# A change to a kernel

A Trainium2 kernel in Tile. Each change is traced through the code before it is run; then its result is given, and at the end why.

## The kernel

This version passes the check below. Lines that stand in the diff are not repeated here, as marked.

~~~python
# ... lines 1 to 24 stand in the diff
@with_exitstack
def tile_two_layers(ctx: ExitStack, tc: tile.TileContext, a: dict, out: bass.AP):
    nc = tc.nc
    x = a["x"]
    B, S, D = x.shape
    TE = a["cond_2048"].shape[1]
# ... lines 31 to 49 stand in the diff
    nc.gpsimd.memset(minus_half, -0.5)
    def load_x(b):
        xt = work.tile([P, NT, D], F32, name="xt", bufs=3)
# ... lines 53 to 156 stand in the diff
        add_h = const.tile([P, NC, B], F32, name=f"add_h{i}")
        for c in range(NC):
            e_ps = bank()
            for s in range(2):
# ... lines 161 to 174 stand in the diff
                add[:, c], scale, col(f"ln{i}y_b", c), shift, ALU.mult, ALU.add
            )
# ... lines 177 to 182 stand in the diff
            st = small.tile([P, 6], F32, name=f"st{i}", tag="st")
# ... lines 184 to 196 stand in the diff
        ps = bank()
        for c in range(NC):
            for t in range(NT):
                nc.tensor.transpose(ps[:, ds(c * S + t * P, P)], src[:, t, ts(c, P)], ident)
        return ps.rearrange("p (c n) -> p c n", c=NC)
    def layer_input(src, i):
# ... lines 203 to 463 stand in the diff
                next(s)
            except StopIteration:
                running.remove(s)
        turn += 1
_INS = [
    "x", "cond_2048", "mask_BxSx1_fk1", "mask_BxS_ff1",
    "L0_cond_ln_w", "L0_cond_ln_b", "L0_cond_Wq", "L0_cond_bq", "L0_cond_Wk", "L0_cond_bk",
    "L0_cond_Wv", "L0_cond_bv", "L0_cond_W_emb", "L0_cond_b_emb", "L0_cond_ln2_w", "L0_cond_ln2_b",
    "L0_cond_W_out", "L0_cond_b_out",
    "L1_cond_norm_w", "L1_cond_norm_b", "L1_cond_q_w", "L1_cond_q_b", "L1_cond_k_w", "L1_cond_k_b",
    "L1_cond_v_w", "L1_cond_v_b", "L1_cond_emb_w", "L1_cond_emb_b", "L1_cond_sb_norm_w",
    "L1_cond_sb_norm_b", "L1_cond_out_w", "L1_cond_out_b",
]
_OUTS = [((32, 256, 256), "float32")]
def kernel(**inputs):
    import numpy as _np
    import concourse.bacc as _bacc
    import concourse.tile as _tile
    from concourse import mybir as _mybir
    from concourse.bass_utils import run_bass_kernel_spmd as _run
    nc = _bacc.Bacc("TRN2", target_bir_lowering=False, num_devices=1)
    arrays, args = {}, {}
    for name in _INS:
        arr = _np.ascontiguousarray(inputs[name])
        arrays[f"in_{name}_dram"] = arr
        args[name] = nc.dram_tensor(
            f"in_{name}_dram", arr.shape, _mybir.dt.from_np(arr.dtype), kind="ExternalInput"
        ).ap()
    shape, dtype = _OUTS[0]
    out = nc.dram_tensor("out_0_dram", shape, _mybir.dt.from_np(_np.dtype(dtype)), kind="ExternalOutput").ap()
    with _tile.TileContext(nc) as tc:
        tile_two_layers(tc, args, out)
    r = _run(nc, [arrays], core_ids=[0])
    return r.results[0]["out_0_dram"]
~~~

## The check

Each version is built for the chip and then run in the instruction-level simulator with its race detector on. The run must end, and the outputs must be finite and agree with the reference within bounds. A version can fail by a data race, a semaphore race, a deadlock, NaN or inf, wrong values, a read of memory that it has not written, or a refusal by the build. The simulator fills memory that was never written with NaN and refuses most reads of bytes that still belong to an earlier tile. Tile gives a tile its slot at its first write; tiles of one tag take their slots in the order in which the code first writes them, while other ready work may be reordered; a deadlock over slots is found when the kernel is built.

## Change 1, to the kernel above

~~~diff
--- before.py
+++ after.py
@@ -1,24 +1,27 @@
 from contextlib import ExitStack
 import concourse.bass as bass
 import concourse.tile as tile
-from concourse import mybir
+from concourse import bass_isa, mybir
 from concourse.bass import ds, ts
-from concourse.masks import make_block_diagonal, make_identity
+from concourse.masks import make_identity
 from concourse._compat import with_exitstack
 F32 = mybir.dt.float32
+F32R = mybir.dt.float32r
 AF = mybir.ActivationFunctionType
 ALU = mybir.AluOpType
 AX = mybir.AxisListType
 P = 128
 EPS = 1e-5
 MASKED = -1000000.0
-LAG = 7
+LAG = 11
 _VECTORS = [
-    ("ln0_w", 2), ("ln0_b", 2), ("ln0y_w", 2), ("ln0y_b", 2), ("emb0_b", 4),
-    ("ln1_w", 2), ("ln1_b", 2), ("ln1y_w", 2), ("ln1y_b", 2), ("emb1_b", 4),
+    ("ln0_w", "L0_cond_ln_w", 2), ("ln0_b", "L0_cond_ln_b", 2),
+    ("ln0y_w", "L0_cond_ln2_w", 2), ("ln0y_b", "L0_cond_ln2_b", 2), ("emb0_b", "L0_cond_b_emb", 4),
+    ("ln1_w", "L1_cond_norm_w", 2), ("ln1_b", "L1_cond_norm_b", 2),
+    ("ln1y_w", "L1_cond_sb_norm_w", 2), ("ln1y_b", "L1_cond_sb_norm_b", 2), ("emb1_b", "L1_cond_emb_b", 4),
 ]
-_ROW, _at = {"q1_b": 0}, 4
-for _name, _rows in _VECTORS:
+_ROW, _at = {}, 0
+for _name, _, _rows in _VECTORS:
     _ROW[_name] = _at
     _at += _rows
 NROW = _at
@@ -31,19 +34,25 @@
     NT = S // P
     NC = D // P
     NK = TE // P
+    NTOK = B * S // P
+    H1 = 16
     NG = 4
-    NTOK = B * S // P
+    NSLOT = 8
+    MASK_ROWS = slice(3, P, 32)
+    MAX_ROWS = slice(7, P, 32)
     const = ctx.enter_context(tc.tile_pool(name="const", bufs=1))
     work = ctx.enter_context(tc.tile_pool(name="work", bufs=2))
     small = ctx.enter_context(tc.tile_pool(name="small", bufs=4))
+    dram = ctx.enter_context(tc.tile_pool(name="dram", bufs=1, space=bass.MemoryType.DRAM))
     psum = ctx.enter_context(tc.tile_pool(name="psum", bufs=8, space=bass.MemoryType.PSUM))
-    def bank():
-        return psum.tile([P, 512], F32, tag="bank", name="bank")
+    def bank(dtype=F32):
+        return psum.tile([P, 512], dtype, tag="bank", name="bank")
+    def f(ap):
+        return ap.bitcast(F32)
     ident = const.tile([P, P], F32, name="ident")
     make_identity(nc, ident)
-    blocks = const.tile([P, P], F32, name="blocks")
-    make_block_diagonal(nc, blocks, 32)
-    block_ones = blocks.rearrange("p (j l) -> p j l", l=32)[:, :, 0]
+    ident_r = const.tile([P, P], F32R, name="ident_r")
+    nc.vector.tensor_copy(ident_r, ident)
     ones = const.tile([1, P], F32, name="ones")
     nc.gpsimd.memset(ones, 1.0)
     minus_half = const.tile([P, NT], F32, name="minus_half")
@@ -53,104 +62,101 @@
         nc.sync.dma_start(xt, x[b].rearrange("(t p) d -> p t d", p=P))
         return xt
     x_first = load_x(0)
-    m_rows = const.tile([NTOK, 2, P], F32, name="m_rows")
-    nc.sync.dma_start(m_rows[:, 0, :], a["mask_BxSx1_fk1"].rearrange("b (t p) o -> (b t) (p o)", p=P))
-    nc.sync.dma_start(m_rows[:, 1, :], a["mask_BxS_ff1"].rearrange("b (t p) -> (b t) p", p=P))
     rows = const.tile([NROW, P], F32, name="rows")
-    nc.vector.memset(rows, 0.0)
-    nc.vector.memset(rows[0:4, :].rearrange("g (j l) -> g j l", l=32)[:, :, 17], 1.0)
-    nc.sync.dma_start(
-        rows[0:4, :].rearrange("g (j l) -> g j l", l=32)[:, :, 0:16],
-        a["L1_cond_q_b"].rearrange("(g j l) -> g j l", j=4, l=16),
-    )
-    for name, arg in (
-        ("ln0_w", "L0_cond_ln_w"), ("ln0_b", "L0_cond_ln_b"),
-        ("ln0y_w", "L0_cond_ln2_w"), ("ln0y_b", "L0_cond_ln2_b"), ("emb0_b", "L0_cond_b_emb"),
-        ("ln1_w", "L1_cond_norm_w"), ("ln1_b", "L1_cond_norm_b"),
-        ("ln1y_w", "L1_cond_sb_norm_w"), ("ln1y_b", "L1_cond_sb_norm_b"), ("emb1_b", "L1_cond_emb_b"),
-    ):
-        n = a[arg].shape[0] // P
+    for name, arg, n in _VECTORS:
         nc.sync.dma_start(rows[_ROW[name] : _ROW[name] + n, :], a[arg].rearrange("(r p) -> r p", p=P))
-    def load_w(dst, arg):
-        nc.sync.dma_start(dst, a[arg].rearrange("(k p) n -> p k n", p=P))
-    wqv0 = const.tile([P, NC, 2 * D], F32, name="wqv0")
-    load_w(wqv0[:, :, 0:D], "L0_cond_Wq")
-    load_w(wqv0[:, :, D : 2 * D], "L0_cond_Wv")
-    wk0 = const.tile([P, NC, D], F32, name="wk0")
-    load_w(wk0, "L0_cond_Wk")
-    bqv0 = const.tile([1, 2 * D], F32, name="bqv0")
-    nc.sync.dma_start(bqv0[:, 0:D], a["L0_cond_bq"].rearrange("(o n) -> o n", o=1))
-    nc.sync.dma_start(bqv0[:, D : 2 * D], a["L0_cond_bv"].rearrange("(o n) -> o n", o=1))
-    kb0 = const.tile([2, D], F32, name="kb0")
-    nc.vector.memset(kb0, 1.0)
-    nc.sync.dma_start(kb0[1:2, :], a["L0_cond_bk"].rearrange("(o n) -> o n", o=1))
-    cond = work.tile([B, TE], F32, name="cond", tag="p1")
-    nc.sync.dma_start(cond, a["cond_2048"])
-    wemb = [const.tile([P, NK, 2 * D], F32, name=f"wemb{i}") for i in range(2)]
-    load_w(wemb[0], "L0_cond_W_emb")
-    wout = [const.tile([P, NC, D], F32, name=f"wout{i}") for i in range(2)]
-    load_w(wout[0], "L0_cond_W_out")
-    bout = const.tile([P, 2, D], F32, name="bout")
-    for i, arg in enumerate(("L0_cond_b_out", "L1_cond_out_b")):
-        nc.sync.dma_start(bout[:, i, :], a[arg].partition_broadcast(P))
-    wqk1 = [work.tile([P, NC, D], F32, name=f"w{n}", tag="p0") for n in range(2)]
-    load_w(wqk1[0], "L1_cond_q_w")
-    load_w(wqk1[1], "L1_cond_k_w")
-    wv1 = const.tile([P, NC, D], F32, name="wv1")
-    load_w(wv1, "L1_cond_v_w")
-    bv1 = const.tile([1, D], F32, name="bv1")
-    nc.sync.dma_start(bv1, a["L1_cond_v_b"].rearrange("(o n) -> o n", o=1))
-    load_w(wemb[1], "L1_cond_emb_w")
-    load_w(wout[1], "L1_cond_out_w")
-    kb1 = const.tile([2, NG, 4, 32], F32, name="kb1")
-    nc.vector.memset(kb1, 0.0)
-    nc.vector.memset(kb1[:, :, :, 16], 1.0)
-    nc.vector.memset(kb1[0:1, :, :, 16], 0.0)
-    nc.vector.memset(kb1[0:1, :, :, 17], 1.0)
-    nc.sync.dma_start(
-        kb1[1:2, :, :, :].rearrange("o g j l -> o (g j) l")[:, :, 0:16],
-        a["L1_cond_k_b"].rearrange("(o h l) -> o h l", o=1, l=16),
-    )
-    for w in wout:
-        nc.gpsimd.tensor_scalar(w, w, 0.5, None, ALU.mult)
-    wqk1p = const.tile([P, NC, 2, NG * 4, 32], F32, name="wqk1p")
-    nc.gpsimd.memset(wqk1p, 0.0)
-    for n in range(2):
-        for k in range(NC):
-            nc.gpsimd.tensor_copy(
-                wqk1p[:, k, n, :, 0:16], wqk1[n][:, k].rearrange("p (h l) -> p h l", l=16)
-            )
     cols_ps = bank()
     nc.tensor.transpose(cols_ps[:, 0:NROW], rows, ident[:NROW, :NROW])
     cols = const.tile([P, NROW], F32, name="cols")
     nc.vector.tensor_copy(cols, cols_ps[:, 0:NROW])
     def col(name, i=0):
         return cols[:, _ROW[name] + i : _ROW[name] + i + 1]
+    turn_of = [0]
+    def spare(shape, name):
+        turn_of[0] += 1
+        return work.tile(shape, F32, name=name, tag=f"p{turn_of[0] % 4}")
+    def load_w(*args):
+        ws = []
+        for arg in args:
+            w = spare([P, NC, D], "w_raw")
+            nc.sync.dma_start(w, a[arg].rearrange("(k p) n -> p k n", p=P))
+            ws.append(w)
+        return ws
+    def parts(name, ws, engine):
+        n = D * len(ws)
+        hi = const.tile([P, NC, n], F32R, name=f"{name}_hi")
+        lo = const.tile([P, NC, n], F32R, name=f"{name}_lo")
+        for i, w in enumerate(ws):
+            engine.tensor_copy(hi[:, :, ts(i, D)], w)
+            engine.tensor_tensor(lo[:, :, ts(i, D)], w, f(hi[:, :, ts(i, D)]), ALU.subtract)
+        return hi, lo
+    def scaled(ws, name):
+        for w in ws:
+            for k in range(NC):
+                nc.vector.tensor_scalar(w[:, k], w[:, k], col(name, k), None, ALU.mult)
+    def lnb_rep(i):
+        rep = small.tile([P, NC, P], F32, name=f"lnb{i}", tag="lnb", bufs=1)
+        for k in range(NC):
+            nc.vector.tensor_copy(rep[:, k], col(f"ln{i}_b", k).to_broadcast([P, P]))
+        return rep
+    def bias_rows(name, ws, rep, args):
+        n = D * len(args)
+        bc = const.tile([P, n], F32, name=name)
+        for i, arg in enumerate(args):
+            b_row = small.tile([1, D], F32, name="b_row", bufs=1)
+            nc.sync.dma_start(b_row, a[arg].rearrange("(o n) -> o n", o=1))
+            ps = bank()
+            for k in range(NC):
+                nc.tensor.matmul(ps[:, 0:D], rep[:, k], ws[i][:, k], start=(k == 0), stop=False)
+            nc.tensor.matmul(ps[:, 0:D], ones, b_row, start=False, stop=True)
+            nc.vector.tensor_copy(bc[:, ts(i, D)], ps[:, 0:D])
+        return bc
+    rep0 = lnb_rep(0)
+    w_raw = load_w("L0_cond_Wq", "L0_cond_Wv", "L0_cond_Wk")
+    bqvk0 = bias_rows("bqvk0", w_raw, rep0, ("L0_cond_bq", "L0_cond_bv", "L0_cond_bk"))
+    scaled(w_raw, "ln0_w")
+    w0 = parts("w0", w_raw, nc.vector)
+    wout, bout = [], const.tile([P, 2, D], F32, name="bout")
+    def load_out(i, w_arg, b_arg):
+        w = load_w(w_arg)
+        nc.gpsimd.tensor_scalar(w[0], w[0], 0.5, 0.0, ALU.mult, ALU.add)
+        wout.append(parts(f"wout{i}", w, nc.vector))
+        nc.sync.dma_start(bout[:, i, :], a[b_arg].partition_broadcast(P))
+    m_rows = const.tile([NTOK, 2, P], F32, name="m_rows")
+    nc.sync.dma_start(m_rows[:, 0, :], a["mask_BxSx1_fk1"].rearrange("b (t p) o -> (b t) (p o)", p=P))
+    nc.sync.dma_start(m_rows[:, 1, :], a["mask_BxS_ff1"].rearrange("b (t p) -> (b t) p", p=P))
     mcol_ps = bank()
     for i in range(2):
         nc.tensor.transpose(mcol_ps[:, i * NTOK : (i + 1) * NTOK], m_rows[:, i, :], ident[:NTOK, :NTOK])
     mcol = const.tile([P, 2, NTOK], F32, name="mcol")
     nc.vector.tensor_copy(mcol.rearrange("p i n -> p (i n)"), mcol_ps[:, 0 : 2 * NTOK])
-    m_terms = const.tile([NTOK, 2, P], F32, name="m_terms")
-    nc.vector.tensor_scalar(m_terms, m_rows, -1.0, 1.0, ALU.mult, ALU.add)
+    tcol = const.tile([P, NTOK], F32, name="tcol")
+    nc.vector.tensor_scalar(tcol, mcol[:, 0], -1.0, 1.0, ALU.mult, ALU.add)
+    nc.vector.tensor_scalar(tcol, tcol, MASKED, None, ALU.mult)
+    m_terms = work.tile([NTOK, P], F32, name="m_terms", bufs=1)
+    nc.vector.tensor_scalar(m_terms, m_rows[:, 1], -1.0, 1.0, ALU.mult, ALU.add)
     nc.vector.tensor_scalar(m_terms, m_terms, MASKED, None, ALU.mult)
-    def load_terms(b):
-        terms = small.tile([2, NT, 2, P], F32, name="terms", bufs=3)
-        nc.gpsimd.memset(terms, 1.0)
-        for t in range(NT):
-            nc.sync.dma_start(terms[0:1, t], m_terms[b * NT + t : b * NT + t + 1])
-        return terms
-    cond_t = work.tile([B, TE], F32, name="cond_t", tag="p1")
+    t_parts = work.tile([NTOK, 2, P], F32R, name="t_parts", bufs=1)
+    nc.vector.tensor_copy(t_parts[:, 0], m_terms)
+    nc.vector.tensor_tensor(t_parts[:, 1], m_terms, f(t_parts[:, 0]), ALU.subtract)
+    t_dram = dram.tile([2, 2, NTOK, P], F32, name="t_dram")
+    for w in range(2):
+        nc.sync.dma_start(t_dram[w].rearrange("i n p -> n i p"), f(t_parts))
+    cond = spare([B, TE], "cond")
+    nc.sync.dma_start(cond, a["cond_2048"])
+    cond_t = spare([B, TE], "cond_t")
     nc.scalar.activation(cond_t, cond, AF.Tanh, scale=0.5)
-    cond_s = work.tile([B, TE], F32, name="cond_s", tag="p2")
-    nc.vector.scalar_tensor_tensor(cond_s, cond_t, 1.0, cond, ALU.add, ALU.mult)
-    nc.vector.tensor_scalar(cond_s, cond_s, 0.5, None, ALU.mult)
+    nc.vector.scalar_tensor_tensor(cond_t, cond_t, 1.0, cond, ALU.add, ALU.mult)
+    nc.vector.tensor_scalar(cond_t, cond_t, 0.5, None, ALU.mult)
     condT_ps = bank()
     for k in range(NK):
-        nc.tensor.transpose(condT_ps[:, k * B : (k + 1) * B], cond_s[:, ts(k, P)], ident[:B, :B])
+        nc.tensor.transpose(condT_ps[:, k * B : (k + 1) * B], cond_t[:, ts(k, P)], ident[:B, :B])
     condT = const.tile([P, NK, B], F32, name="condT")
     nc.vector.tensor_copy(condT.rearrange("p k b -> p (k b)"), condT_ps[:, 0 : NK * B])
-    def modulation(i):
+    def modulation(i, w_arg):
+        wemb = [spare([P, 2 * D], "wemb") for _ in range(NK)]
+        for k in range(NK):
+            nc.sync.dma_start(wemb[k], a[w_arg][ts(k, P), :])
         mul = const.tile([P, NC, B], F32, name=f"mul{i}")
         add = const.tile([P, NC, B], F32, name=f"add{i}")
         mul_h = const.tile([P, NC, B], F32, name=f"mul_h{i}")
@@ -161,14 +167,14 @@
                 for k in range(NK):
                     nc.tensor.matmul(
                         e_ps[:, s * B : (s + 1) * B],
-                        wemb[i][:, k, ts(s * NC + c, P)],
+                        wemb[k][:, ts(s * NC + c, P)],
                         condT[:, k, :],
                         start=(k == 0),
                         stop=(k == NK - 1),
                     )
-            scale = small.tile([P, B], F32, name="scale")
+            scale = small.tile([P, B], F32, name="scale", bufs=2)
             nc.vector.tensor_scalar(scale, e_ps[:, 0:B], col(f"emb{i}_b", c), 1.0, ALU.add, ALU.add)
-            shift = small.tile([P, B], F32, name="shift")
+            shift = small.tile([P, B], F32, name="shift", bufs=2)
             nc.vector.tensor_scalar(shift, e_ps[:, B : 2 * B], col(f"emb{i}_b", NC + c), None, ALU.add)
             nc.vector.tensor_scalar(mul[:, c], scale, col(f"ln{i}y_w", c), None, ALU.mult)
             nc.vector.scalar_tensor_tensor(
@@ -177,6 +183,38 @@
         nc.vector.tensor_scalar(mul_h, mul, 0.5, None, ALU.mult)
         nc.vector.tensor_scalar(add_h, add, 0.5, None, ALU.mult)
         return mul, add, mul_h, add_h
+    def by_row(ap):
+        return ap.rearrange("p (u w r) -> p w r u", w=2, r=16)
+    def layer1_weights():
+        w_raw = load_w("L1_cond_q_w", "L1_cond_k_w", "L1_cond_v_w")
+        for n in range(2):
+            w = spare([P, NC, D], "w_perm")
+            for k in range(NC):
+                for c in range(NC):
+                    nc.gpsimd.tensor_scalar(
+                        w[:, k, ts(c, P)].rearrange("p (w r u) -> p w r u", w=2, u=4), by_row(w_raw[n][:, k, ts(c, P)]),
+                        1.0, 0.0, ALU.mult, ALU.add,
+                    )
+            w_raw[n] = w
+        b_rows = const.tile([4, 2, P], F32, name="b_rows")
+        for n, arg in enumerate(("L1_cond_q_b", "L1_cond_k_b")):
+            nc.sync.dma_start(b_rows[2 * n : 2 * n + 2, 0], a[arg].rearrange("(c p) -> c p", p=P))
+        nc.vector.tensor_copy(
+            b_rows[:, 1].rearrange("p (w r u) -> p w r u", w=2, u=4), by_row(b_rows[:, 0])
+        )
+        qk_bias = const.tile([P, 4], F32, name="qk_bias")
+        b_ps = bank()
+        for n in range(4):
+            for k in range(NC):
+                nc.tensor.matmul(
+                    b_ps[:, n : n + 1], w_raw[n // NC][:, k, ts(n % NC, P)], col("ln1_b", k), start=(k == 0), stop=(k == NC - 1)
+                )
+        nc.tensor.transpose(b_ps[:, 4:8], b_rows[:, 1], ident[:4, :4])
+        nc.vector.tensor_copy(qk_bias, b_ps[:, 0:4])
+        nc.vector.tensor_tensor(qk_bias, b_ps[:, 4:8], qk_bias, ALU.add)
+        bv1 = bias_rows("bv1", w_raw[2:], lnb_rep(1), ("L1_cond_v_b",))
+        scaled(w_raw, "ln1_w")
+        return parts("w1", w_raw, nc.vector), qk_bias, bv1
     def normalized(src, i):
         mv = small.tile([P, NT, 2], F32, name=f"mv{i}", tag="mv")
         for t in range(NT):
@@ -184,13 +222,15 @@
             nc.vector.bn_stats(st, src[:, t, :])
             nc.vector.bn_aggr(mv[:, t, :], st)
         ve = small.tile([P, NT], F32, name=f"ve{i}", tag="ve")
-        nc.gpsimd.tensor_scalar(ve, mv[:, :, 1], EPS, None, ALU.add)
+        nc.gpsimd.tensor_scalar(ve, mv[:, :, 1], 1.0, EPS, ALU.mult, ALU.add)
         rstd = small.tile([P, NT], F32, name=f"rstd{i}", tag="rstd")
         nc.gpsimd.tensor_tensor(rstd, ve, minus_half, ALU.pow)
-        dst = work.tile([P, NT, D], F32, name=f"nrm{i}", tag="nrm", bufs=4)
-        for t in range(NT):
-            nc.vector.tensor_scalar(
-                dst[:, t, :], src[:, t, :], mv[:, t, 0:1], rstd[:, t : t + 1], ALU.subtract, ALU.mult
+        off = small.tile([P, NT], F32, name=f"off{i}", tag="off")
+        nc.vector.scalar_tensor_tensor(off, mv[:, :, 0], -1.0, rstd, ALU.mult, ALU.mult)
+        dst = work.tile([P, NT, D], F32, name=f"nrm{i}", tag="nrm", bufs=3)
+        for t in range(NT):
+            nc.gpsimd.tensor_scalar(
+                dst[:, t, :], src[:, t, :], rstd[:, t : t + 1], off[:, t : t + 1], ALU.mult, ALU.add
             )
         return dst
     def transposed(src):
@@ -203,261 +243,260 @@
         nrm = normalized(src, i)
         yield
         ps = transposed(nrm)
-        dst = work.tile([P, NC, S], F32, name=f"xnT{i}", tag="xnT", bufs=3)
-        nc.scalar.activation(
-            dst[:, 0], ps[:, 0], AF.Identity, bias=col(f"ln{i}_b", 0), scale=col(f"ln{i}_w", 0)
-        )
-        nc.vector.tensor_scalar(
-            dst[:, 1], ps[:, 1], col(f"ln{i}_w", 1), col(f"ln{i}_b", 1), ALU.mult, ALU.add
-        )
-        return dst
+        hi = work.tile([P, NC, S], F32R, name=f"xh{i}", tag="xh", bufs=2)
+        lo = work.tile([P, NC, S], F32R, name=f"xl{i}", tag="xl", bufs=2)
+        nc.scalar.copy(hi, ps)
+        nc.vector.tensor_tensor(lo, ps, f(hi), ALU.subtract)
+        return hi, lo
+    def project(o, lhs, rhs):
+        n = 0
+        for k in range(NC):
+            for i, j in ((0, 0), (0, 1), (1, 0)):
+                nc.tensor.matmul(o, lhs(i, k), rhs(j, k), start=(n == 0), stop=(n == 3 * NC - 1))
+                n += 1
     def output_block(y, resid, mods, i, b):
         mul, add, mul_h, add_h = mods
-        base = work.tile([P, NT, D], F32, name=f"base{i}", tag="base", bufs=3)
-        for t in range(NT):
-            nc.gpsimd.tensor_tensor(base[:, t, :], resid[:, t, :], bout[:, i, :], ALU.add)
+        base = work.tile([P, NT, D], F32, name=f"base{i}", tag="base", bufs=2)
+        nc.gpsimd.tensor_tensor(base, resid, bout[:, i : i + 1, :].to_broadcast([P, NT, D]), ALU.add)
         nrm = normalized(y, f"{i}y")
         yield
         ps = transposed(nrm)
-        th = work.tile([P, NC, S], F32, name=f"th{i}", tag="th", bufs=3)
-        h = work.tile([P, NC, S], F32, name=f"h{i}", tag="h", bufs=3)
+        th = work.tile([P, NC, S], F32, name=f"th{i}", tag="th", bufs=2)
+        h = work.tile([P, NC, S], F32, name=f"h{i}", tag="h", bufs=2)
         for c in range(NC):
             nc.scalar.activation(
                 th[:, c], ps[:, c], AF.Tanh, bias=add_h[:, c, b : b + 1], scale=mul_h[:, c, b : b + 1]
             )
-            nc.vector.tensor_scalar(
-                h[:, c], ps[:, c], mul[:, c, b : b + 1], add[:, c, b : b + 1], ALU.mult, ALU.add
+            nc.scalar.activation(
+                h[:, c], ps[:, c], AF.Identity, bias=add[:, c, b : b + 1], scale=mul[:, c, b : b + 1]
             )
         nc.vector.scalar_tensor_tensor(h, th, 1.0, h, ALU.add, ALU.mult)
+        hp = [work.tile([P, NC, S], F32R, name=f"h{n}{i}", tag=f"hp{n}", bufs=2) for n in range(2)]
+        nc.gpsimd.tensor_scalar(hp[0], h, 1.0, 0.0, ALU.mult, ALU.add)
+        nc.gpsimd.tensor_tensor(hp[1], h, f(hp[0]), ALU.subtract)
         yield
         o_ps = bank()
         for t in range(NT):
-            for c in range(NC):
-                nc.tensor.matmul(
-                    o_ps[:, ts(t, D)], h[:, c, ts(t, P)], wout[i][:, c, :],
-                    start=(c == 0), stop=(c == NC - 1),
-                )
-        res = work.tile([P, NT, D], F32, name=f"res{i}", tag="res", bufs=3)
+            project(o_ps[:, ts(t, D)], lambda i_, k: hp[i_][:, k, ts(t, P)], lambda j, k: wout[i][j][:, k, :])
+        res = work.tile([P, NT, D], F32, name=f"res{i}", bufs=(3, 2)[i])
         nc.vector.tensor_tensor(res, o_ps.rearrange("p (t d) -> p t d", t=NT), base, ALU.add)
         return res
-    def layer0(xt, terms, mods, b):
-        xnT = yield from layer_input(xt, 0)
-        yield
-        kT_ps = bank()
-        for c in range(NC):
-            o = kT_ps[:, ts(c, S)]
-            nc.tensor.matmul(o, wk0[:, 0, ts(c, P)], xnT[:, 0], start=True, stop=False)
-            nc.tensor.matmul(o, wk0[:, 1, ts(c, P)], xnT[:, 1], start=False, stop=False)
-            nc.tensor.matmul(o, kb0[:, ts(c, P)], terms[:, :, 0, :], start=False, stop=True)
-        kT_ps = kT_ps.rearrange("p (c n) -> p c n", c=NC)
-        nkmax = small.tile([P, NC], F32, name="nkmax")
-        nc.vector.tensor_reduce(nkmax, kT_ps, AX.X, ALU.max, negate=True)
-        ekT = work.tile([P, NC, S], F32, name="ekT")
-        ksum = small.tile([P, NC], F32, name="ksum")
-        for c in range(NC):
-            nc.scalar.activation(
-                ekT[:, c], kT_ps[:, c], AF.Exp, bias=nkmax[:, c : c + 1], accum_out=ksum[:, c : c + 1]
-            )
-        rk = small.tile([P, NC], F32, name="rk")
-        nc.vector.reciprocal(rk, ksum)
-        v = work.tile([P, NT, D], F32, name="v")
+    NBUF = 2
+    att_bufs = [const.tile([P, NC, 4, 33], F32, name=f"att{n}") for n in range(NBUF)]
+    v0_bufs = [const.tile([P, NT, 8, 33], F32, name=f"v0_{n}") for n in range(NBUF)]
+    for n in range(NBUF):
+        nc.gpsimd.memset(att_bufs[n], 0.0)
+        for j in range(4):
+            nc.vector.memset(att_bufs[n][32 * j : 32 * j + 32, :, j, 32], 1.0)
+        nc.gpsimd.memset(v0_bufs[n][:, :, :, 32], 1.0)
+    def layer0(xt, mods, b):
+        att, v = att_bufs[b % NBUF], v0_bufs[b % NBUF]
+        xp = yield from layer_input(xt, 0)
+        yield
+        kk = work.tile([P, NT, D], F32, name="kk")
+        k_ps = bank()
+        for t in range(NT):
+            project(k_ps[:, ts(t, D)], lambda i, k: xp[i][:, k, ts(t, P)], lambda j, k: w0[j][:, k, 2 * D : 3 * D])
+        for t in range(NT):
+            nc.vector.scalar_tensor_tensor(
+                kk[:, t], k_ps[:, ts(t, D)], tcol[:, b * NT + t : b * NT + t + 1], bqvk0[:, 2 * D : 3 * D],
+                ALU.add, ALU.add,
+            )
+        kmax = work.tile([P, D], F32, name="kmax", bufs=1)
+        nc.vector.tensor_tensor(kmax, kk[:, 0], kk[:, 1], ALU.max)
+        kmax_all = work.tile([P, D], F32, name="kmax_all", bufs=1)
+        nc.gpsimd.partition_all_reduce(kmax_all, kmax, P, bass_isa.ReduceOp.max)
+        nc.gpsimd.tensor_tensor(kk, kk, kmax_all.unsqueeze(1).to_broadcast([P, NT, D]), ALU.subtract)
+        nc.scalar.activation(kk, kk, AF.Exp)
         eq = work.tile([P, NT, D], F32, name="eq")
+        vb = work.tile([P, NT, D], F32, name="vb", bufs=1)
+        for t in range(NT):
+            qv_ps = bank()
+            project(qv_ps, lambda i, k: xp[i][:, k, ts(t, P)], lambda j, k: w0[j][:, k, 0 : 2 * D])
+            nc.vector.tensor_tensor(eq[:, t], qv_ps[:, 0:D], bqvk0[:, 0:D], ALU.add)
+            nc.vector.tensor_tensor(vb[:, t], qv_ps[:, D : 2 * D], bqvk0[:, D : 2 * D], ALU.add)
+            nc.gpsimd.tensor_scalar(
+                v[:, t, :, 0:32], vb[:, t].rearrange("p (h l) -> p h l", l=32),
+                mcol[:, 0, ds(b * NT + t, 1)], 0.0, ALU.mult, ALU.add,
+            )
         qmax = small.tile([P, NT, 8], F32, name="qmax")
-        for t in range(NT):
-            qv_ps = bank()
-            nc.tensor.matmul(qv_ps, xnT[:, 0, ts(t, P)], wqv0[:, 0, :], start=True, stop=False)
-            nc.tensor.matmul(qv_ps, xnT[:, 1, ts(t, P)], wqv0[:, 1, :], start=False, stop=False)
-            nc.tensor.matmul(qv_ps, ones, bqv0, start=False, stop=True)
-            qh = qv_ps[:, 0:D].rearrange("p (h l) -> p h l", l=32)
-            nc.vector.tensor_reduce(qmax[:, t, :], qh, AX.X, ALU.max)
-            nc.vector.tensor_tensor(
-                eq[:, t, :].rearrange("p (h l) -> p h l", l=32),
-                qh,
-                qmax[:, t, :].unsqueeze(2).to_broadcast([P, 8, 32]),
-                ALU.subtract,
-            )
-            nc.scalar.activation(
-                v[:, t, :], qv_ps[:, D : 2 * D], AF.Copy, scale=mcol[:, 0, ds(b * NT + t, 1)]
-            )
+        eqh = eq.rearrange("p t (h l) -> p (t h) l", l=32)
+        qmaxh = qmax.rearrange("p t h -> p (t h)")
+        nc.vector.tensor_reduce(qmaxh, eqh, AX.X, ALU.max)
+        nc.gpsimd.tensor_tensor(eqh, eqh, qmaxh.unsqueeze(2).to_broadcast([P, NT * 8, 32]), ALU.subtract)
         nc.scalar.activation(eq, eq, AF.Exp)
         yield
-        ek_ps = bank()
-        for t in range(NT):
-            for c in range(NC):
-                nc.tensor.transpose(ek_ps[:, ds(t * D + c * P, P)], ekT[:, c, ts(t, P)], ident)
-        ek = work.tile([P, NT, D], F32, name="ek")
-        nc.scalar.copy(ek.rearrange("p t d -> p (t d)"), ek_ps)
         eqT_ps = transposed(eq)
         eqT = work.tile([P, NC, S], F32, name="eqT")
         nc.scalar.copy(eqT, eqT_ps)
-        yield
-        att_ps = bank()
-        att = work.tile([P, NC, P], F32, name="att")
+        a_ps = bank()
+        a_ps = a_ps[:, 0 : NC * 33].rearrange("p (c l) -> p c l", c=NC)
         for c in range(NC):
             for t in range(NT):
-                nc.tensor.matmul(
-                    att_ps[:, ts(c, P)], ek[:, t, ts(c, P)], v[:, t, ts(c, P)],
-                    start=(t == 0), stop=(t == NT - 1),
-                )
-        for c in range(NC):
-            nc.vector.scalar_tensor_tensor(
-                att[:, c, :], att_ps[:, ts(c, P)], rk[:, c : c + 1], blocks, ALU.mult, ALU.mult
-            )
-        yield
-        y = work.tile([P, NT, D], F32, name="y0")
+                for j in range(4):
+                    nc.tensor.matmul(
+                        a_ps[32 * j : 32 * j + 32, c, :], kk[:, t, ds(c * P + 32 * j, 32)], v[:, t, 4 * c + j, :],
+                        start=(t == 0), stop=(t == NT - 1),
+                    )
+        rk = small.tile([P, NC], F32, name="rk")
+        nc.vector.reciprocal(rk, a_ps[:, :, 32])
+        for j in range(4):
+            q = slice(32 * j, 32 * j + 32)
+            nc.vector.tensor_tensor(
+                att[q, :, j, 0:32], a_ps[q, :, 0:32], rk[q].unsqueeze(2).to_broadcast([32, NC, 32]), ALU.mult
+            )
+        yield
+        y = work.tile([P, NT, D], F32, name="y0", tag="y")
+        rq = small.tile([P, NT, 8], F32, name="rq")
         for t in range(NT):
             y_ps = bank()
             for c in range(NC):
                 nc.tensor.matmul(
-                    y_ps[:, ts(c, P)], eqT[:, c, ts(t, P)], att[:, c, :], start=True, stop=True
+                    y_ps[:, ts(c, 132)], eqT[:, c, ts(t, P)], att[:, c].rearrange("p j l -> p (j l)"),
+                    start=True, stop=True,
                 )
-                nc.tensor.matmul(
-                    y_ps[:, ds(D + 4 * c, 4)], eqT[:, c, ts(t, P)], block_ones, start=True, stop=True
-                )
-            rq = small.tile([P, 8], F32, name="rq")
-            nc.vector.reciprocal(rq, y_ps[:, D : D + 8])
+            yh = y_ps[:, 0 : 2 * 132].rearrange("p (h l) -> p h l", l=33)
+            nc.vector.reciprocal(rq[:, t], yh[:, :, 32])
             nc.vector.tensor_tensor(
-                y[:, t, :].rearrange("p (h l) -> p h l", l=32),
-                y_ps[:, 0:D].rearrange("p (h l) -> p h l", l=32),
-                rq.unsqueeze(2).to_broadcast([P, 8, 32]),
-                ALU.mult,
+                y[:, t].rearrange("p (h l) -> p h l", l=32), yh[:, :, 0:32],
+                rq[:, t].unsqueeze(2).to_broadcast([P, 8, 32]), ALU.mult,
             )
         yield
         return (yield from output_block(y, xt, mods, 0, b))
-    NBUF = 2
-    va_bufs = [const.tile([P, NT, 16, 32], F32, name=f"va{n}") for n in range(NBUF)]
-    mx_bufs = [const.tile([P, NT, NG, 4, 32], F32, name=f"mx{n}") for n in range(NBUF)]
+    va_bufs = [const.tile([P, NT, H1, 32], F32, name=f"va{n}") for n in range(NBUF)]
+    qs_bufs = [const.tile([P, NSLOT, S], F32R, name=f"qs{n}") for n in range(NBUF)]
+    ks_bufs = [const.tile([P, NSLOT, S], F32R, name=f"ks{n}") for n in range(NBUF)]
+    one_zero = const.tile([4, 2, S], F32, name="one_zero")
+    nc.gpsimd.memset(one_zero[:, 0], 1.0)
+    nc.gpsimd.memset(one_zero[:, 1], 0.0)
     for n in range(NBUF):
         nc.gpsimd.memset(va_bufs[n], 0.0)
         nc.gpsimd.memset(va_bufs[n][:, :, :, 16], 1.0)
-        nc.gpsimd.memset(mx_bufs[n], 0.0)
-    def layer1(xt, terms, mods, b):
-        va, mx = va_bufs[b % NBUF], mx_bufs[b % NBUF]
-        xnT = yield from layer_input(xt, 1)
-        yield
-        qT = work.tile([P, NG, S], F32, name="qT")
-        kT = work.tile([P, NG, S], F32, name="kT")
+        nc.gpsimd.memset(f(qs_bufs[n]), 0.0)
+        nc.gpsimd.memset(f(ks_bufs[n]), 0.0)
+        nc.sync.dma_start(f(qs_bufs[n])[MASK_ROWS], one_zero[:, 0].unsqueeze(1).to_broadcast([4, NSLOT, S]))
+        nc.sync.dma_start(f(ks_bufs[n])[MAX_ROWS], one_zero[:, 0].unsqueeze(1).to_broadcast([4, NSLOT, S]))
+    def place(h):
+        return h % 2, (h % 8) // 2 * NC + h // 8
+    def layer1(xt, mods, weights, b):
+        w1, qk_bias, bv1 = weights
+        va, qs, ks = va_bufs[b % NBUF], qs_bufs[b % NBUF], ks_bufs[b % NBUF]
+        xp = yield from layer_input(xt, 1)
+        yield
+        nc.sync.dma_start(
+            f(ks)[MASK_ROWS],
+            t_dram[:, :, ts(b, NT)].rearrange("w i t p -> (w i) (t p)").unsqueeze(1).to_broadcast([4, NSLOT, S]),
+        )
+        nc.sync.dma_start(f(qs)[MAX_ROWS], one_zero[:, 1].unsqueeze(1).to_broadcast([4, NSLOT, S]))
+        for n, dst, order in ((1, ks, (0, 1, 0)), (0, qs, (0, 0, 1))):
+            ps = bank()
+            for c in range(NC):
+                project(
+                    ps[:, ts(c, S)], lambda i, k: w1[i][:, k, ds(n * D + c * P, P)], lambda j, k: xp[j][:, k],
+                )
+            hi = work.tile([P, NC, S], F32R, name=f"qk_hi{n}", tag="qk_hi", bufs=2)
+            lo = work.tile([P, NC, S], F32R, name=f"qk_lo{n}", tag="qk_lo", bufs=2)
+            for c in range(NC):
+                bias = qk_bias[:, 2 * n + c : 2 * n + c + 1]
+                nc.scalar.activation(hi[:, c], ps[:, ts(c, S)], AF.Identity, bias=bias)
+                nc.vector.scalar_tensor_tensor(
+                    lo[:, c], ps[:, ts(c, S)], bias, f(hi[:, c]), ALU.add, ALU.subtract
+                )
+            for m, part in enumerate(order):
+                nc.sync.dma_start(f(dst)[m:P:4], f((hi, lo)[part]))
+            yield
+        v_ps = bank()
+        bm = work.tile([P, NT, D], F32, name="bm", bufs=1)
+        for t in range(NT):
+            project(v_ps[:, ts(t, D)], lambda i, k: xp[i][:, k, ts(t, P)], lambda j, k: w1[j][:, k, 2 * D : 3 * D])
+            m = mcol[:, 1, ds(b * NT + t, 1)]
+            nc.gpsimd.tensor_scalar(bm[:, t], bv1, m, 0.0, ALU.mult, ALU.add)
+            nc.vector.scalar_tensor_tensor(
+                va[:, t, :, 0:16], v_ps[:, ts(t, D)].rearrange("p (h l) -> p h l", l=16), m,
+                bm[:, t].rearrange("p (h l) -> p h l", l=16), ALU.mult, ALU.add,
+            )
+        yield
+        mx = small.tile([P, 2, NSLOT, NT], F32, name="mx", bufs=2)
+        for s in range(NSLOT):
+            for w in range(2):
+                s_ps = bank()
+                rows = slice(64 * w, 64 * w + 64)
+                for t in range(NT):
+                    nc.tensor.matmul(
+                        s_ps[:, ts(t, S)], qs[rows, s, ts(t, P)], ks[rows, s, :], start=True, stop=True
+                    )
+                nc.vector.tensor_reduce(
+                    mx[:, w, s], s_ps.rearrange("p (t n) -> p t n", t=NT), AX.X, ALU.max, negate=True
+                )
+            if s % 2 == 1:
+                yield
+        mp = small.tile([P, NT, 2, 2, NSLOT], F32R, name="mp", bufs=2)
+        for t in range(NT):
+            nc.vector.tensor_copy(mp[:, t, :, 0], mx[:, :, :, t])
+            nc.vector.tensor_tensor(mp[:, t, :, 1], mx[:, :, :, t], f(mp[:, t, :, 0]), ALU.subtract)
+        m_ps = bank(F32R)
+        for t in range(NT):
+            nc.tensor.transpose(m_ps[0:32, ts(t, P)], mp[:, t].rearrange("p w i s -> p (w i s)"), ident_r)
+        m_row = work.tile([32, S], F32R, name="m_row")
+        nc.scalar.copy(m_row, f(m_ps[0:32, 0:S]))
+        nc.sync.dma_start(f(qs)[MAX_ROWS], f(m_row))
+        yield
+        yield
+        yT = work.tile([P, NG, S], F32, name="yT")
         for g2 in range(NG // 2):
-            k_ps = bank()
-            q_ps = bank()
+            yT_ps = bank()
             for gg in range(2):
                 g = 2 * g2 + gg
-                heads = slice(4 * g, 4 * g + 4)
-                o = k_ps[:, ts(gg, S)]
-                nc.tensor.matmul(o, wqk1p[:, 0, 1, heads, :], xnT[:, 0], start=True, stop=False)
-                nc.tensor.matmul(o, wqk1p[:, 1, 1, heads, :], xnT[:, 1], start=False, stop=False)
-                nc.tensor.matmul(o, kb1[:, g], terms[:, :, 1, :], start=False, stop=True)
-                o = q_ps[:, ts(gg, S)]
-                nc.tensor.matmul(o, wqk1p[:, 0, 0, heads, :], xnT[:, 0], start=True, stop=False)
-                nc.tensor.matmul(o, wqk1p[:, 1, 0, heads, :], xnT[:, 1], start=False, stop=True)
-            nc.vector.tensor_copy(
-                kT[:, 2 * g2 : 2 * g2 + 2, :], k_ps.rearrange("p (g n) -> p g n", g=2)
-            )
-            for gg in range(2):
-                nc.scalar.activation(
-                    qT[:, 2 * g2 + gg, :], q_ps[:, ts(gg, S)], AF.Identity, bias=col("q1_b", 2 * g2 + gg)
-                )
-            yield
-        v_ps = bank()
-        for t in range(NT):
-            o = v_ps[:, ts(t, D)]
-            nc.tensor.matmul(o, xnT[:, 0, ts(t, P)], wv1[:, 0, :], start=True, stop=False)
-            nc.tensor.matmul(o, xnT[:, 1, ts(t, P)], wv1[:, 1, :], start=False, stop=False)
-            nc.tensor.matmul(o, ones, bv1, start=False, stop=True)
-        for t in range(NT):
-            nc.scalar.activation(
-                va[:, t, :, 0:16],
-                v_ps[:, ts(t, D)].rearrange("p (h l) -> p h l", l=16),
-                AF.Copy,
-                scale=mcol[:, 1, ds(b * NT + t, 1)],
-            )
-        qTm = work.tile([P, NG, S], F32, name="qTm")
-        yT = work.tile([P, NG, S], F32, name="yT")
-        quad = [slice(32 * j, 32 * j + 32) for j in range(4)]
-        def maxima(g):
-            s_ps = [bank() for _ in range(4)]
-            for t in range(NT):
+                p = []
                 for j in range(4):
-                    nc.tensor.matmul(
-                        s_ps[j][:, ts(t, S)], qT[quad[j], g, ts(t, P)], kT[quad[j], g, :],
-                        start=True, stop=True,
-                    )
-            for j in range(4):
-                nc.vector.tensor_reduce(
-                    mx[:, :, g, j, 16], s_ps[j].rearrange("p (t n) -> p t n", t=NT),
-                    AX.X, ALU.max, negate=True,
-                )
-        def less_maxima(g):
-            m_ps = bank()
-            for t in range(NT):
-                nc.tensor.transpose(
-                    m_ps[:, ts(t, P)], mx[:, t, g].rearrange("p j l -> p (j l)"), ident
-                )
-            nc.vector.tensor_tensor(qTm[:, g, :], m_ps[:, 0:S], qT[:, g, :], ALU.add)
-        def exponentials(g):
-            s_ps = [bank() for _ in range(4)]
-            for t in range(NT):
-                for j in range(4):
-                    nc.tensor.matmul(
-                        s_ps[j][:, ts(t, S)], kT[quad[j], g, ts(t, P)], qTm[quad[j], g, :],
-                        start=True, stop=True,
-                    )
-            p = [work.tile([P, NT, S], F32, name=f"p{j}") for j in range(4)]
-            for j in range(4):
-                nc.scalar.activation(p[j].rearrange("p t n -> p (t n)"), s_ps[j], AF.Exp)
-            return p
-        def values(g, p):
-            yT_ps = bank()
-            for t in range(NT):
-                for j in range(4):
-                    nc.tensor.matmul(
-                        yT_ps[quad[j], 0:S], va[:, t, 4 * g + j, :], p[j][:, t, :],
-                        start=(t == 0), stop=(t == NT - 1),
-                    )
-            nc.vector.tensor_copy(yT[:, g, :], yT_ps[:, 0:S])
-        yield
-        ps = {}
-        for n in range(NG + 3):
-            if n < NG:
-                maxima(n)
+                    w, s = place(4 * g + j)
+                    rows = slice(64 * w, 64 * w + 64)
+                    s_ps = bank()
+                    for t in range(NT):
+                        nc.tensor.matmul(
+                            s_ps[:, ts(t, S)], ks[rows, s, ts(t, P)], qs[rows, s, :], start=True, stop=True
+                        )
+                    p.append(work.tile([P, NT, S], F32, name=f"p{j}"))
+                    nc.scalar.activation(p[j].rearrange("p t n -> p (t n)"), s_ps, AF.Exp)
                 yield
-            if 0 <= n - 1 < NG:
-                less_maxima(n - 1)
-            if 0 <= n - 2 < NG:
-                ps[n - 2] = exponentials(n - 2)
+                for t in range(NT):
+                    for j in range(4):
+                        nc.tensor.matmul(
+                            yT_ps[32 * j : 32 * j + 32, ts(gg, S)], va[:, t, 4 * g + j, :], p[j][:, t, :],
+                            start=(t == 0), stop=(t == NT - 1),
+                        )
                 yield
-            if 0 <= n - 3 < NG:
-                values(n - 3, ps.pop(n - 3))
-                yield
-        y = work.tile([P, NT, D], F32, name="y1")
+            nc.scalar.copy(yT[:, 2 * g2 : 2 * g2 + 2, :], yT_ps.rearrange("p (g n) -> p g n", g=2))
+        y = work.tile([P, NT, D], F32, name="y1", tag="y")
         for t in range(NT):
             y_ps = bank()
             for g in range(NG):
                 nc.tensor.transpose(y_ps[:, ts(g, P)], yT[:, g, ts(t, P)], ident)
             yh = y_ps.rearrange("p (h l) -> p h l", l=32)
-            rs = small.tile([P, 16], F32, name="rs")
+            rs = small.tile([P, H1], F32, name="rs")
             nc.vector.reciprocal(rs, yh[:, :, 16])
             nc.vector.tensor_tensor(
-                y[:, t, :].rearrange("p (h l) -> p h l", l=16),
-                yh[:, :, 0:16],
-                rs.unsqueeze(2).to_broadcast([P, 16, 16]),
-                ALU.mult,
+                y[:, t].rearrange("p (h l) -> p h l", l=16), yh[:, :, 0:16],
+                rs.unsqueeze(2).to_broadcast([P, H1, 16]), ALU.mult,
             )
         yield
         return (yield from output_block(y, xt, mods, 1, b))
-    def sequence(b, mods):
+    load_out(0, "L0_cond_W_out", "L0_cond_b_out")
+    mods = [modulation(0, "L0_cond_W_emb")]
+    weights1 = layer1_weights()
+    load_out(1, "L1_cond_out_w", "L1_cond_out_b")
+    mods.append(modulation(1, "L1_cond_emb_w"))
+    def sequence(b):
         xt = x_first if b == 0 else load_x(b)
-        terms = load_terms(b)
-        yield
-        x1 = yield from layer0(xt, terms, mods[0], b)
-        yield
-        x2 = yield from layer1(x1, terms, mods[1], b)
-        nc.gpsimd.dma_start(out[b].rearrange("(t p) d -> p t d", p=P), x2)
-    mods = [modulation(0), modulation(1)]
+        yield
+        x1 = yield from layer0(xt, mods[0], b)
+        yield
+        x2 = yield from layer1(x1, mods[1], weights1, b)
+        nc.sync.dma_start(out[b].rearrange("(t p) d -> p t d", p=P), x2)
     running, begun, turn = [], 0, 0
     while begun < B or running:
         if begun < B and turn % LAG == 0:
-            running.append(sequence(begun, mods))
+            running.append(sequence(begun))
             begun += 1
         for s in list(running):
             try:
~~~

### Trace

1. Hunks in order:
- H1: `F32R`, `LAG` 7→11, `_ROW` from 0, `NROW` = 24.
- H2: `MASK_ROWS` 3,35,67,99; `MAX_ROWS` 7,39,71,103; `dram` pool; `bank(dtype)`; `ident_r`.
- H3: `spare` over tags p0–p3 (2 slots each); hi/lo weights; `bias_rows`; `tcol`, `t_parts`, `t_dram`; `wemb` in spares.
- H4: `wemb[k]`; `scale`, `shift` bufs 2.
- H5: `layer1_weights`, `b_ps`, `qk_bias`.
- H6: `off`; `nrm` bufs 3, on GpSimd.
- H7: `project`, both layers rewritten, `att/v0/qs/ks` buffers, store moved to `nc.sync`.

2. Do all `wemb` tiles fit? Each is read by all four (c, s) groups, so NK tiles live together in 8 slots; NK = 16 would block. TE is not printed. The passing code bounds it. At TE = 2048 its total is about 260 KiB and at 1024 about 222 KiB, both over the roughly 208 KiB that the Trainium skill, "SBUF — State Buffer", gives as usable. At 512 it is about 198 KiB. The trace takes NK = 4.

3. Spare sequence: q,v,k → p1,p2,p3; `cond` p0; `cond_t` p1; out0 p2; `wemb` p3,p0,p1,p2; layer-1 raw p3,p0,p1; `w_perm` p2,p3; out1 p0; `wemb` p1,p2,p3,p0. The second `w_perm` (p3) reads raw k, which sits in p0. Each third tile of a tag waits on a tile whose readers need only earlier tiles. No cycle forms.

4. Space per partition, in bytes.
- const: four 512 tiles 2048, small columns 160, w0 12288, bqvk0 3072, bout 2048, wout 8192, m_rows 1024, mcol 512, tcol 256, condT 512, mods 2048, w1 12288, b_rows 1024, bv1 1024, att 2112, v0 4224, va 8192, qs/ks 32768, one_zero 2048 = 95840.
- work, in KiB: xt 6, p 16, terms 1.5, nrm 6, xh/xl 8, base/th/h 12, hp 8, res 10, kk 4, kmax 2, eq 4, vb 2, eqT 4, y 4, qk 8, bm 2, m_row 2, yT 8 = 107.5, or 110080 bytes.
- small: about 4864.
- Total 210784 against about 212,800, leaving about 2,000 bytes.

5. Interleaving. Segment n runs after yield n; a sequence has 32 segments, so three overlap, 11 turns apart. Sequences b and b+2 share `NBUF` buffers 22 turns apart. `ks`/`qs` run from 11 to 26, `va` 13–27, `att`/`v` 3–5. All spans are under 22, so for the layer-1 buffers b = 0's last read is coded at turn 27 and b = 2's first write at turn 33. The same holds for 29 and 31.

6. Slots, turns modulo 11: `base` 6–8 and 7–9, two live of 2. `hp` 7–8 and 8–9. `y` 5–6 and 6–7. `xh` 2–3 and 10–2. `res0` spans 8–29, at most two live of 3. `nrm` at most two of 3. `p{j}` lives one turn. `yT_ps` holds one bank from 21 to 24 and from 25 to 28; every other bank is read within its own segment, so seven circulate from the free pool.

7. Folded layer norm: `bias_rows` and `b_ps` read the weights before `scaled` rewrites them, a tracked dependency. This gives b·W + bias, then w∘W. `qk_bias` column `2 * n + c` has q at n = 0, matching `w1` columns `n * D`. `b_rows[:, 0]` has rows 0–3 written by two DMAs before the permuting copy.

8. PSUM groups. The Trainium skill, "PSUM — Partial Sum Buffer", states that a first matmul clears the bits, not the data, of the bank on the quadrants it writes. `b_ps` column n closes at k = 1 before n+1 starts. In `a_ps` the four j use separate quadrants and c = 0 finishes t = 1 before c = 1 starts. `yT_ps` does likewise for gg. `project` closes six matmuls per region. The two 64-row tiles w = 0, 1 each take a fresh `bank()`, so no bank gets two row tiles while live.

9. Layer 0: `kk` = projection + `tcol` + bias, max over both t and all partitions, then Exp. Column 32 of `v` is 1.0 from the memset, giving the unmasked sum; the max token contributes 1, so `rk` is finite. `att` is zeroed whole, with column 32 set on quadrant j, so `yh[:, :, 32]` is the per-head query sum, at least 1. 264 columns fit a bank. GpSimd operands `kk`, `kmax`, `vb`, `h`, `bv1` are all SBUF.

10. Scatter `f(dst)[m:P:4]` ← `hi`. Source partition 64w+4r+u, chunk c, has flat row 128w+8r+2u+c. The destination [32, 8] gives i = 16w+r, slot 2u+c, partition 64w+4r+m. Head h = 8c+2u+w. `place(0)` = (0,0), `place(9)` = (1,1), `place(15)` = (1,7), all matching. Orders k (hi,lo,hi) and q (hi,hi,lo) give hi·hi + lo·hi + hi·lo. Only dim 0 steps partitions on each SBUF side. Whether the builder accepts the two differing shapes of 65536 elements each is not printed.

11. Rows ≡ 3 mod 4: the memsets zero all of `qs`, `ks`. `qs[MASK_ROWS]` = 1 meets `ks[MASK_ROWS]` from `t_dram`, whose (w i) order puts hi, lo on 3, 35 and 67, 99; both w are written, and as a pool tile its reads follow its writes. `ks[MAX_ROWS]` = 1. Does b−2's maximum leak into the first pass? `dma_start(f(qs)[MAX_ROWS], one_zero[:, 1]...)` zeroes it in segment 11. `mp` (w i s) transposes into 32 rows, landing as [4, 8] on 7, 39, 71, 103 in the same order. Rounding left in the maximum cancels through `rs`.

12. `F32R` legality. The Trainium skill, "DMA: Bandwidth & Descriptors", says a float32r destination casts and needs GpSimd's queue; every `nc.sync` DMA on an `F32R` tile here goes through `f(...)`, a float32 view. The `m_ps` transpose has `F32R` input, identity and output, 4 bytes each. On `F32R` operands filled through float32 views, GpSimd `F32R` outputs and `partition_all_reduce` set-up, the Trainium skill does not say.

13. Removed blocks (`terms`, `kb0`, `kb1`, `qTm`, `mx_bufs`) carried no hand-written waits, and no printed line still names them.

14. Weighing: no printed line yields a certain fault. Open risks, in order met: a build refusal over `F32R` handling, the reshaping DMAs or the 2 KiB margin; a slot deadlock if TE were larger, which step 2 argues against; precision of the hi/lo mask. The riskiest new access is the first-pass read of `qs[MAX_ROWS]` in a reused buffer, closed by the zeroing DMA from `one_zero[:, 1]`. The forecast is a pass.

Verdict before the run: it passes the check (chance of passing: 62 in 100).

### Result

The version passed the check.

## Why change 1 passed

A near version deadlocked:

~~~text
DeadlockException: Deadlock detected!
Tile base1_2140 (needed by I-2141, InstTensorTensor from kernel.py::244) is waiting for a slot of tag 'base' of pool 'work' (bufs=2); all of that tag's slots are held by base0_2061, base1_1620.
Tile xt_3698 (needed by I-3699, InstDMACopy from kernel.py::63) is waiting for a slot of tag 'xt' (without tag= or offset=, a tile's tag is its name) of pool 'work' (bufs=3); all of that tag's slots are held by xt_2138, xt_2658, xt_3178.
Tile res1_1783 (needed by I-1784, InstTensorTensor from kernel.py::266) is waiting for a slot of tag 'res' of pool 'work' (bufs=3); all of that tag's slots are held by res0_1199, res0_1687, res0_813.
[cut]
~~~

From that version to this one (the hunks that bear on the fault; 13 others are left out):

~~~diff
--- before.py
+++ after.py
@@ -14,5 +14,5 @@
 EPS = 1e-5
 MASKED = -1000000.0
-LAG = 7
+LAG = 11
 _VECTORS = [
     ("ln0_w", "L0_cond_ln_w", 2), ("ln0_b", "L0_cond_ln_b", 2),
@@ -194,7 +210,7 @@
                     b_ps[:, n : n + 1], w_raw[n // NC][:, k, ts(n % NC, P)], col("ln1_b", k), start=(k == 0), stop=(k == NC - 1)
                 )
-        nc.vector.tensor_tensor(
-            qk_bias, b_ps[:, 0:4], cols[:, _ROW["q1_b"] : _ROW["q1_b"] + 4], ALU.add
-        )
+        nc.tensor.transpose(b_ps[:, 4:8], b_rows[:, 1], ident[:4, :4])
+        nc.vector.tensor_copy(qk_bias, b_ps[:, 0:4])
+        nc.vector.tensor_tensor(qk_bias, b_ps[:, 4:8], qk_bias, ALU.add)
         bv1 = bias_rows("bv1", w_raw[2:], lnb_rep(1), ("L1_cond_v_b",))
         scaled(w_raw, "ln1_w")
~~~

The weak place is the slot count of tiles that live across yields while several sequences interleave. The rule comes from the code and the builder's slot handling: a tag has `bufs` slots, taken at first write in code order, so if the tiles of a tag that are live together in the generator schedule exceed `bufs`, the next first write waits, and the build deadlocks when the read that would free a slot waits on that write in turn.

In the near version `tag="res", bufs=3` served both layers, and `LAG = 7` began a sequence every 7 turns. A `res0` is written in segment 8 and last read in segment 29, by the `base` add of layer 1, so it spans 21 turns. When `res1` of sequence b is written in segment 31, sequences b+1, b+2 and b+3 hold `res0`, written at turns 15, 22 and 29, counted with this version's yields. The message shows exactly that: `res1_1783` waits on `res0_1199, res0_1687, res0_813`. The `base` wait likely closes the cycle, since `base1_1620` is freed only by the blocked `res1` add and `base1_2140` is the read that would free a `res0`. The `xt` wait follows.

Here `name=f"res{i}", bufs=(3, 2)[i]` gives each layer its own tag, and `LAG = 11` leaves at most two `res0` live of three. Either line alone was not run. The near version built no program; the simulator pass settles nothing about the chip.

The trace in hindsight. The forecast was right. Step 6 decided it: `res0` spans segments 8–29, at most two live of 3 at `LAG = 11`; it did not note that the separate tags for `res0` and `res1` also guard this. Step 5's counts hold: the last score matmuls fall in segment 26 and the last `va` read in 27, before turn 33. Steps 2 and 4 rested on an inferred NK = 4, since TE is not printed. Step 2's "about 260 KiB" at TE = 2048 is too low: `wemb` adds 48 KiB, tags `p1` and `p2` add 12 each and `condT` adds 1.5 to the 198, giving about 271 KiB, which leaves its conclusion standing. The pass settles, for the build and the simulator only, the doubts over `F32R`, the reshaping DMAs and space.

To carry over. When a change alters the yields, `LAG`, tags or `bufs` of interleaved generator sequences, number the segments and, for each tag, count the tiles live at once from first write to last read across all running sequences, including tiles of different layers that share the tag, and compare with `bufs`.
